# Rescheduled start-up and first two phases, a split first load, and evenly split output matmuls in the last phases

A Trainium2 kernel in raw Bass, reviewed for correctness before it was run.

## The reference

~~~python
import numpy as np
import jax
import jax.numpy as jnp
def _softmax(x, axis=-1):
    return jax.nn.softmax(x, axis=axis)
def _gelu(x):
    return jax.nn.gelu(x, approximate=True)
def _silu(x):
    return jax.nn.silu(x)
def _sigmoid(x):
    return jax.nn.sigmoid(x)
def _layernorm(x, axis=-1, eps=1e-05):
    m = jnp.mean(x, axis=axis, keepdims=True)
    v = jnp.var(x, axis=axis, keepdims=True)
    return (x - m) / jnp.sqrt(v + eps)
def _scatter_add(tgt, idx, src, axis=0):
    return tgt.at[idx].add(src)
def _segment_sum(src, seg, n):
    return jax.ops.segment_sum(src, seg, n)
kernel_name = 'mk_conv_seq_d1_conv_nchw512_r2_243efe'
def setup_inputs(seed: int=0):
    np.random.seed(seed)
    _w = jnp.asarray
    def _rec_inputs():
        import jax
        import jax.numpy as jnp
        _gk = jax.random.key(seed)
        x = -9.26e-05 + 0.9999 * jax.random.normal(jax.random.fold_in(_gk, 1), (32, 256, 48, 48), jnp.float32)
        return x
    x = _rec_inputs()
    def _L0_conv_setup():
        import jax, jax.numpy as jnp
        import numpy as np
        G = 32
        EPS = 1e-05
        N_ITER = 10
        def isqrt_newton_schulz(A, num_iters):
            B, dim, _ = A.shape
            normA = jnp.linalg.norm(A.reshape(B, -1), axis=1)[:, None, None]
            Y = A / normA
            I = jnp.eye(dim, dtype=A.dtype)[None]
            Z = jnp.broadcast_to(I, A.shape)
            for _ in range(num_iters):
                T = 0.5 * (3.0 * I - Z @ Y)
                Y = Y @ T
                Z = T @ Z
            return Z / jnp.sqrt(normA)
        key = jax.random.key(seed)
        kx, kw, kb = jax.random.split(key, 3)
        x = jax.random.normal(kx, (32, 256, 48, 48), dtype=jnp.float32)
        weight1 = jnp.eye(G, dtype=jnp.float32)[None] + 0.01 * jax.random.normal(kw, (1, G, G), dtype=jnp.float32)
        bias1 = 0.01 * jax.random.normal(kb, (1, G, 1), dtype=jnp.float32)
        return {'x': x, 'weight1': weight1, 'bias1': bias1}
    _L0_conv_all = _L0_conv_setup()
    _L0_conv_in = {k: v for k, v in _L0_conv_all.items() if k in ('weight1', 'bias1')}
    del _L0_conv_all
    return {'x': x, 'L0_conv_weight1': _L0_conv_in['weight1'], 'L0_conv_bias1': _L0_conv_in['bias1']}
def reference(x, L0_conv_weight1, L0_conv_bias1):
    import jax
    import jax.numpy as jnp
    def _L0_conv_ref(x, weight1, bias1):
        import jax, jax.numpy as jnp
        import numpy as np
        G = 32
        EPS = 1e-05
        N_ITER = 10
        def isqrt_newton_schulz(A, num_iters):
            B, dim, _ = A.shape
            normA = jnp.linalg.norm(A.reshape(B, -1), axis=1)[:, None, None]
            Y = A / normA
            I = jnp.eye(dim, dtype=A.dtype)[None]
            Z = jnp.broadcast_to(I, A.shape)
            for _ in range(num_iters):
                T = 0.5 * (3.0 * I - Z @ Y)
                Y = Y @ T
                Z = T @ Z
            return Z / jnp.sqrt(normA)
        N, C, H, W = x.shape
        x1 = x.reshape(N, C // G, G, H, W).transpose(0, 2, 1, 3, 4).reshape(N, G, -1)
        mean = x1.mean(-1, keepdims=True)
        xc = x1 - mean
        M = xc.shape[2]
        cov = xc @ xc.transpose(0, 2, 1) / M + EPS * jnp.eye(G, dtype=x.dtype)
        decorr = isqrt_newton_schulz(cov, N_ITER)
        y = weight1 @ decorr @ xc + bias1
        return y.reshape(N, G, C // G, H, W).transpose(0, 2, 1, 3, 4).reshape(N, C, H, W)
    def _gn(v, G=32, eps=1e-05):
        B_, C_, H_, W_ = v.shape
        g = v.reshape(B_, G, C_ // G, H_, W_)
        m = jnp.mean(g, axis=(2, 3, 4), keepdims=True)
        s = jnp.var(g, axis=(2, 3, 4), keepdims=True)
        return ((g - m) / jnp.sqrt(s + eps)).reshape(v.shape)
    def _ln_c(v, eps=1e-06):
        m = jnp.mean(v, axis=1, keepdims=True)
        s = jnp.var(v, axis=1, keepdims=True)
        return (v - m) / jnp.sqrt(s + eps)
    def _ln_t(v, eps=1e-05):
        m = jnp.mean(v, axis=-1, keepdims=True)
        s = jnp.var(v, axis=-1, keepdims=True)
        return (v - m) / jnp.sqrt(s + eps)
    def _to_tokens(v):
        B_, C_, H_, W_ = v.shape
        return v.reshape(B_, C_, H_ * W_).transpose(0, 2, 1)
    def _from_tokens(t, like):
        B_, C_, H_, W_ = like.shape
        return t.transpose(0, 2, 1).reshape(B_, C_, H_, W_)
    x = _L0_conv_ref(x, L0_conv_weight1, L0_conv_bias1)
    return x
_drawn_inputs = setup_inputs
def setup_inputs(seed=0):
    import zlib
    import numpy as np
    out = dict(_drawn_inputs(seed))
    spreads = {}
    factors = {'L0_conv_bias1': 5.583}
    for name, (base, spread) in spreads.items():
        noise = np.random.default_rng([zlib.crc32(name.encode()), seed]).standard_normal(out[name].shape)
        drawn = base * np.exp(spread * noise) if base else spread * noise
        out[name] = jnp.asarray(drawn.astype(out[name].dtype))
    for name, factor in factors.items():
        out[name] = (out[name] * factor).astype(out[name].dtype)
    return out
~~~

## The kernel before

This version passed the check below.

~~~python
from contextlib import ExitStack
import concourse.bass as bass
from concourse import mybir
FP32 = mybir.dt.float32
FP32R = mybir.dt.float32r
ALU = mybir.AluOpType
ACT = mybir.ActivationFunctionType
AX = mybir.AxisListType
IMAGES, CHANNELS, PIXELS = 32, 256, 48 * 48
G = 32
P = 128
BLOCKS = P // G
HALVES = CHANNELS // P
SAMPLES = CHANNELS // G * PIXELS
EPS = 1e-5
NEWTON = 10
PAIR = 2
PAIRS = IMAGES // PAIR
SLOTS = 8
PERIOD = SLOTS // PAIR
Q = PAIR * G
SHIFT_PIXELS = PIXELS // 2
PIECES = 3
PIECE = PIXELS // PIECES
IMAGE_PIECES = HALVES * PIECES
PIECE_BLOCKS = PIECE // P
ACT_HIGH = (2, 4)
SHIFT_AT = 1
CENTRE_PARTS = 2
RESTS = HALVES * CENTRE_PARTS
PLAIN = 2
BANK = 512
GATHER, NORM, NEXT_0 = 0, 1, 2
FOLD = NEXT_0 + 1 + 2 * (NEWTON - 1)
SPREAD = FOLD + 1
STEPS = SPREAD + 1
ASIDE = NEXT_0 + 4
EXTRA = [int(ASIDE <= t < ASIDE + 4) for t in range(STEPS)]
DVE_OPS = [m + e for m, e in zip([4, 5] + [1] * (STEPS - 3) + [2], EXTRA)]
DVE_TOTAL = sum(DVE_OPS)
PLACES = [1, 2] + list(range(4, STEPS + 2))
FLAT = PAIR * IMAGE_PIECES
STEP_AT = {place: t for t, place in enumerate(PLACES)}
assert PLACES[-1] == 2 * FLAT
BULK = [["S5"], ["T"], ["T"], [("S", 0)], ["T", "T"], [("S", 1), "T"],
        ["T", "T"], ["T"], [("S", 3)], ["T", "T"], ["E"], ["T", "T"],
        ["S5"], ["T", "T"], [("S", 0)], ["T", "T"], [("S", 1)], ["T", "T"],
        ["T"], ["T"], [("S", 3)], ["T", "T"], ["E"], ["T", "T"]]
C_COV, C_REST, C_OUTER, C_NORM = 0, G, G + RESTS, 2 * G + RESTS
C_PRODUCT, C_NEXT, C_SPREAD, C_OFFSET = 0, 2 * Q, 2 * Q, 0
def dve_after(step):
    return sum(DVE_OPS[:step + 1])
def dve_needed(step):
    return dve_after(step - 1) - EXTRA[step - 1]
def whiten(nc, x, weight, bias, out):
    x_v = x.rearrange("n (h p) a b -> n p h (a b)", h=HALVES)
    out_v = out.rearrange("n (h p) a b -> n p h (a b)", h=HALVES)
    ctx = ExitStack()
    with ctx:
        def sb(name, shape, dt=FP32):
            return ctx.enter_context(nc.sbuf_tensor(name, shape, dt))
        def pb(name, shape):
            return ctx.enter_context(nc.psum_tensor(name, shape, FP32))
        def sem(name):
            return ctx.enter_context(nc.semaphore(name))
        xs = [sb(f"image{i}", [P, HALVES, PIXELS]) for i in range(SLOTS)]
        xt = [sb(f"transposed{i}", [P, PIECE]) for i in range(PIECES)]
        with ExitStack() as early:
            whole = [early.enter_context(nc.sbuf_tensor(f"whole{i}", [P, 2, PIECE], FP32)) for i in range(IMAGE_PIECES)]
        parts = [sb(f"parts{i}", [P, 2, PIECE], FP32R) for i in range(IMAGE_PIECES)]
        junk = sb("junk", [P, SHIFT_PIXELS], mybir.dt.bfloat16)
        eye = sb("eye", [P, P])
        eye_col = sb("eye_col", [P, G])
        mean_col = sb("mean_col", [P, G])
        shift_mat = sb("shift_mat", [P, P])
        blocks = sb("blocks", [P, BLOCKS, G])
        pick = sb("pick", [Q, PAIR, BLOCKS, G])
        eps_eye = sb("eps_eye", [Q, G])
        blocks2 = sb("blocks2", [Q, PAIR, G])
        eye15 = sb("eye15", [Q, 2, Q])
        w_nat = sb("w_nat", [P, G])
        w_t = sb("w_t", [P, G])
        b_col = sb("b_col", [P, 1])
        shift_sum = sb("shift_sum", [P, 2])
        shift = sb("shift", [P, 2])
        masked = sb("masked", [P, 2, BLOCKS, G])
        stats = sb("stats", [P, 2, PAIR, 2 * G + RESTS])
        d_col = sb("d_col", [Q, 1])
        d_mask = sb("d_mask", [Q, PAIR])
        outer = sb("outer", [Q, G])
        cov = sb("cov", [Q, G])
        cov_sq = sb("cov_sq", [Q, G])
        col_all = sb("col", [P, 11])
        yz_all = sb("yz", [P, 2, Q])
        tu_all = sb("tu", [P, 2, Q])
        col, yz, tu = col_all[0:Q, :], yz_all[0:Q], tu_all[0:Q]
        folded = sb("folded", [Q, BLOCKS, G])
        apply_w = sb("apply_w", [P, 2, PAIR, BLOCKS, G])
        y_bias = sb("y_bias", [P, 2, PAIR])
        credits = sb("credits", [P, 24])
        ROW, ROOT, RECIP, TWICE, HALF_RN, HALF_ROOT, RECIP2, QUOTIENT, RSQ = (col[:, i:i + 1] for i in range(9))
        cov_ps = pb("cov_ps", [P, 2, BANK])
        y_ps = pb("y_ps", [P, 2, 2 * BANK])
        chain_ps = pb("chain_ps", [P, BANK])
        shift_ps = pb("shift_ps", [P, BANK])
        consts_in = sem("consts_in")
        loaded = [[sem(f"loaded{i}_{h}") for h in range(HALVES)] for i in range(SLOTS)]
        stored = [[sem(f"stored{i}_{h}") for h in range(HALVES)] for i in range(SLOTS)]
        eye_ready = sem("eye_ready")
        setup_pool = sem("setup_pool")
        setup_dve = sem("setup_dve")
        shift_mat_ready = sem("shift_mat_ready")
        consts_ready = sem("consts_ready")
        summed = sem("summed")
        shift_ready = sem("shift_ready")
        shift_copied = sem("shift_copied")
        centred = sem("centred")
        transposed = sem("transposed")
        high_dve = sem("high_dve")
        high_act = sem("high_act")
        low_ready = sem("low_ready")
        cov_done = sem("cov_done")
        cov_read = sem("cov_read")
        stats_ready = sem("stats_ready")
        chain_pe = sem("chain_pe")
        chain_dve = sem("chain_dve")
        chain_act = sem("chain_act")
        y_done = sem("y_done")
        y_read = sem("y_read")
        block = ctx.enter_context(nc.Block())
        def exists(r, c):
            return not isinstance(r, int) or 0 <= c < PAIRS
        def image(r, c, i):
            return PAIR * PERIOD * r + PAIR * c + i
        def slot_of(c, i):
            return PAIR * (c % PERIOD) + i
        def later(c, i, d):
            return c + (i + d) // PAIR, (i + d) % PAIR
        def plain(r, c):
            return isinstance(r, int) and c < PLAIN
        def split_piece(r, c, i, q):
            return IMAGE_PIECES * (image(r, c, i) - PAIR * PLAIN) + q
        def high_of(r, c, i, q, writer):
            mine = [p for p in range(IMAGE_PIECES) if (p in ACT_HIGH) == (writer == "act")]
            return len(mine) * (image(r, c, i) - PAIR * PLAIN) + mine.index(q) + 1
        def places(r, c):
            for f in range(FLAT):
                for m in range(2):
                    if f == 0 and m == 0:
                        t, pair = STEP_AT[2 * FLAT], c - 2
                    else:
                        t, pair = STEP_AT.get(2 * f + m), c - 1
                    yield f, m, t if exists(r, pair) else None, pair
        def output_at(c, f):
            pair, flat = (c - 2, f - 1) if f else (c - 3, FLAT - 1)
            return pair, flat // IMAGE_PIECES, flat % IMAGE_PIECES
        def phases(eng, phase):
            steady = (PAIRS - 3) // PERIOD
            for c in range(3):
                phase(0, c)
            with eng.Fori(0, steady) as r:
                for c in range(3, 3 + PERIOD):
                    phase(r, c)
            for c in range(3 + PERIOD * steady, PAIRS + 3):
                phase(0, c)
        def by_piece(r, c, i):
            return isinstance(r, int) and (c, i) == (PAIRS - 1, PAIR - 1)
        @block.sync
        def _(sp):
            for n in range(SLOTS):
                for h in range(HALVES):
                    sp.dma_start(xs[n][:, h, :], x_v[n, :, h, :]).then_inc(loaded[n][h], 16)
                if n == PAIR - 1:
                    for b in range(BLOCKS):
                        sp.dma_start(w_nat[G * b:G * (b + 1), :], weight[0]).then_inc(consts_in, 16)
                        sp.dma_start(b_col[G * b:G * (b + 1), :], bias[0]).then_inc(consts_in, 16)
            with sp.Fori(0, IMAGES // SLOTS - 1) as r:
                for n in range(SLOTS):
                    for h in range(HALVES):
                        sp.wait_ge(stored[n][h], 16 * r + 16)
                        sp.dma_start(xs[n][:, h, :], x_v[bass.ds(SLOTS * r + SLOTS + n, 1), :, h, :].rearrange("o p s -> p (o s)")).then_inc(loaded[n][h], 16)
        @block.gpsimd
        def _(pool):
            nc.gpsimd.memset(eye[:], 0.0).then_inc(setup_pool, 1)
            pool.wait_ge(setup_pool, 1)
            nc.gpsimd.affine_select(out=eye[:], in_=eye[:], compare_op=ALU.not_equal, fill=1.0, base=0,
                                    pattern=[[-1, P]], channel_multiplier=1).then_inc(eye_ready, 1)
            with pool.Fori(0, IMAGES - PAIR * PLAIN) as n:
                highs = {True: 0, False: 0}
                for q in range(IMAGE_PIECES):
                    by_act = q in ACT_HIGH
                    highs[by_act] += 1
                    if by_act:
                        pool.wait_ge(high_act, len(ACT_HIGH) * n + highs[True])
                    else:
                        pool.wait_ge(high_dve, (IMAGE_PIECES - len(ACT_HIGH)) * n + highs[False])
                    nc.gpsimd.tensor_tensor(parts[q][:, 1, :], xt[q % PIECES][:], parts[q][:, 0, :].bitcast(FP32),
                                            ALU.subtract).then_inc(low_ready, 1)
        @block.scalar
        def _(act):
            def sum_shift(r, c, i):
                n = image(r, c, i)
                act.wait_ge(loaded[slot_of(c, i)][0], 16 * (r + c // PERIOD) + 16)
                nc.scalar.activation(junk[:], xs[slot_of(c, i)][:, 0, 0:SHIFT_PIXELS], ACT.Identity,
                                     accum_out=shift_sum[:, i:i + 1]).then_inc(summed, 1)
            def centre(r, c, i, k):
                n = image(r, c, i)
                h, o = k // CENTRE_PARTS, k % CENTRE_PARTS * (PIXELS // CENTRE_PARTS)
                if k == 0:
                    act.wait_ge(shift_ready, n + 1)
                    nc.scalar.copy(shift[:, i:i + 1], shift_ps[:, 0:1]).then_inc(shift_copied, 1)
                    act.wait_ge(shift_copied, n + 1 + 1)
                part = xs[slot_of(c, i)][:, h, o:o + PIXELS // CENTRE_PARTS]
                act.wait_ge(loaded[slot_of(c, i)][h], 16 * (r + c // PERIOD) + 16)
                nc.scalar.activation(part, part, ACT.Identity, bias=shift[:, i:i + 1],
                                     accum_out=stats[:, c % 2, i, 2 * G + k:2 * G + k + 1]).then_inc(centred, 1)
            def high(r, c, i, q):
                act.wait_ge(transposed, 2 * (IMAGE_PIECES * image(r, c, i) + q) + 2)
                act.wait_ge(cov_done, IMAGE_PIECES * image(r, c, i) + q + 1)
                nc.scalar.copy(parts[q][:, 0, :], xt[q % PIECES][:]).then_inc(high_act, 1)
            def output(r, c, i, q):
                m = IMAGE_PIECES * image(r, c, i) + q
                h, o = q // PIECES, q % PIECES * PIECE
                if i == 0 and q == 0:
                    act.wait_ge(chain_dve, DVE_TOTAL * (PERIOD * r + c) + DVE_TOTAL)
                act.wait_ge(y_done, m + 1)
                slot = xs[slot_of(c, i)]
                nc.scalar.activation(slot[:, h, o:o + PIECE], y_ps[:, q % 2, 0:PIECE], ACT.Identity,
                                     bias=y_bias[:, c % 2, i:i + 1]).then_inc(y_read, 1)
                if by_piece(r, c, i):
                    act.wait_ge(y_read, m + 1 + 2)
                    act.dma_start(out_v[image(r, c, i), :, h, o:o + PIECE], slot[:, h, o:o + PIECE]).then_inc(
                        stored[slot_of(c, i)][h], 16)
                elif q % PIECES == PIECES - 1:
                    act.wait_ge(y_read, m + 1 + 2)
                    n = image(r, c, i)
                    dst = out_v[n, :, h, :] if isinstance(n, int) else out_v[bass.ds(n, 1), :, h, :].rearrange("o p s -> p (o s)")
                    act.dma_start(dst, slot[:, h, :]).then_inc(stored[slot_of(c, i)][h], 16)
            def root(r, c, half):
                s = PERIOD * r + c
                if half:
                    act.wait_ge(chain_dve, DVE_TOTAL * s + dve_after(NORM))
                    nc.scalar.activation(HALF_ROOT, HALF_RN, ACT.Sqrt, scale=0.5).then_inc(chain_act, 1)
                else:
                    act.wait_ge(chain_pe, STEPS * s + NORM + 1)
                    nc.scalar.activation(ROOT, chain_ps[0:Q, C_NORM:C_NORM + 1], ACT.Sqrt).then_inc(chain_act, 1)
            def phase(r, c):
                for f in range(FLAT):
                    i, q = f // IMAGE_PIECES, f % IMAGE_PIECES
                    if f in (1, 2) and exists(r, c - 1):
                        root(r, c - 1, f == 2)
                    done = output_at(c, f)
                    if exists(r, done[0]):
                        output(r, *done)
                    following, ahead = later(c, i, 1), later(c, i, 2)
                    for p in ACT_HIGH:
                        if q == p + 1 and exists(r, following[0]) and not plain(r, following[0]):
                            high(r, *following, p)
                    if exists(r, ahead[0]):
                        if q == 0:
                            sum_shift(r, *ahead)
                        elif q <= RESTS:
                            centre(r, *ahead, q - 1)
            for i in range(PAIR):
                sum_shift(0, 0, i)
                for k in range(RESTS):
                    centre(0, 0, i, k)
            phases(act, phase)
            for n in range(SLOTS):
                for h in range(HALVES):
                    stores = IMAGES // SLOTS + (PIECES - 1 if n == SLOTS - 1 else 0)
                    act.wait_ge(stored[n][h], 16 * stores)
        @block.vector
        def _(dve):
            done = [0]
            def then(ins):
                done[0] += 1
                ins.then_inc(setup_dve, 1)
                dve.wait_ge(setup_dve, done[0])
            dve.wait_ge(eye_ready, 1)
            for b in range(BLOCKS):
                rows = slice(G * b, G * (b + 1))
                then(nc.vector.tensor_copy(eye_col[rows, :], eye[rows, rows]))
            for b in range(BLOCKS):
                then(nc.vector.tensor_scalar(shift_mat[:, G * b:G * (b + 1)], eye_col[:],
                                             -1.0 / (BLOCKS * SHIFT_PIXELS), None, ALU.mult))
            nc.vector.memset(credits[:, 0:1], 0.0).then_inc(shift_copied, 1)
            nc.vector.memset(credits[:, 1:2], 0.0).then_inc(shift_mat_ready, 1)
            for padded in (col_all, yz_all, blocks):
                then(nc.vector.memset(padded[:], 0.0))
            then(nc.vector.memset(tu_all[:], 0.0))
            for b in range(BLOCKS):
                then(nc.vector.memset(blocks[G * b:G * (b + 1), b, :], 1.0))
            then(nc.vector.tensor_scalar(mean_col[:], eye_col[:], 1.0 / SAMPLES, None, ALU.mult))
            then(nc.vector.tensor_scalar(eps_eye[:], eye_col[0:Q, :], EPS, None, ALU.mult))
            for b in range(BLOCKS):
                for i in range(PAIR):
                    then(nc.vector.tensor_copy(pick[:, i, b, :], eye[0:Q, G * i:G * (i + 1)]))
            then(nc.vector.tensor_scalar(blocks2[:], blocks[0:Q, 0:PAIR, :], 2.0, None, ALU.mult))
            for m in range(2):
                then(nc.vector.tensor_scalar(eye15[:, m, :], eye[0:Q, 0:Q], 1.5, None, ALU.mult))
            ahead = [stats_ready] + [cov_read, y_read] * 2 + [cov_done] * IMAGE_PIECES + [low_ready] * PIECES
            for i, free in enumerate(ahead):
                nc.vector.memset(credits[:, 2 + i:3 + i], 0.0).then_inc(free, 1)
            nc.vector.memset(credits[:, 2 + len(ahead):3 + len(ahead)], 0.0).then_inc(consts_ready, 1)
            def transpose(r, c, i, k):
                q, part = k // 2, k % 2
                h, o = q // PIECES, q % PIECES
                a = PIECE // 2 * part
                z = a + PIECE // 2
                of_half = PIECE * o + a
                if of_half % (PIXELS // CENTRE_PARTS) == 0:
                    dve.wait_ge(centred, RESTS * image(r, c, i) + CENTRE_PARTS * h + of_half // (PIXELS // CENTRE_PARTS) + 1)
                if plain(r, c):
                    if part == 0:
                        dve.wait_ge(cov_done, IMAGE_PIECES * image(r, c, i) + q + 1)
                    dst = whole[q][:, 0, a:z]
                else:
                    if part == 0:
                        dve.wait_ge(low_ready, split_piece(r, c, i, q) + 1)
                    dst = xt[o][:, a:z]
                nc.vector.transpose(dst, xs[slot_of(c, i)][:, h, of_half:of_half + PIECE // 2]).then_inc(transposed, 1)
            def high(r, c, i, q):
                m = IMAGE_PIECES * image(r, c, i) + q
                dve.wait_ge(transposed, 2 * m + 2)
                dve.wait_ge(cov_done, m + 1)
                nc.vector.tensor_copy(parts[q][:, 0, :], xt[q % PIECES][:]).then_inc(high_dve, 1)
            def covariance_out(r, c, i):
                n = image(r, c, i)
                dve.wait_ge(cov_done, IMAGE_PIECES * (n + 1) + IMAGE_PIECES)
                dve.wait_ge(stats_ready, n + 1)
                kinds = 1 if plain(r, c) else 2
                nc.vector.tensor_tensor(masked[:, 0:kinds],
                                        cov_ps[:, i, 0:kinds * P].rearrange("p (m b g) -> p m b g", m=kinds, b=BLOCKS),
                                        blocks[:].unsqueeze(1).to_broadcast([P, kinds, BLOCKS, G]), ALU.mult).then_inc(cov_read, 1)
                dve.wait_ge(cov_read, n + 1 + 2)
                nc.vector.tensor_reduce(stats[:, c % 2, i, 0:kinds * G].rearrange("p (m g) -> p m g", m=kinds),
                                        masked[:, 0:kinds].rearrange("p m b g -> p m g b"),
                                        AX.X, ALU.add).then_inc(stats_ready, 1)
            def diagonal(dst, src, n, rows, count):
                return nc.vector.tensor_tensor(
                    dst, src.unsqueeze(2).to_broadcast([rows, n, count, G]),
                    blocks[0:rows, 0:count, :].unsqueeze(1).to_broadcast([rows, n, count, G]), ALU.mult)
            def chain(r, c, t):
                s = PERIOD * r + c
                at = [dve_after(t - 1) if t else 0]
                dve.wait_ge(chain_pe, STEPS * s + t + 1)
                def link(ins):
                    at[0] += 1
                    ins.then_inc(chain_dve, 1)
                    dve.wait_ge(chain_dve, DVE_TOTAL * s + at[0])
                product = chain_ps[0:Q, C_PRODUCT:C_PRODUCT + 2 * Q].rearrange("p (m g) -> p m g", m=2)
                following = chain_ps[0:Q, C_NEXT:C_NEXT + 2 * Q].rearrange("p (m g) -> p m g", m=2)
                if t == GATHER:
                    link(nc.vector.tensor_reduce(d_col[:], chain_ps[0:Q, C_REST:C_REST + RESTS], AX.X, ALU.add))
                    link(nc.vector.scalar_tensor_tensor(out=outer[:], in0=chain_ps[0:Q, C_OUTER:C_OUTER + G],
                                                        scalar=d_col[:, 0:1], in1=eps_eye[:],
                                                        op0=ALU.mult, op1=ALU.subtract))
                    link(nc.vector.scalar_tensor_tensor(out=cov[:], in0=chain_ps[0:Q, C_COV:C_COV + G], scalar=1.0,
                                                        in1=outer[:], op0=ALU.mult, op1=ALU.subtract))
                    link(nc.vector.scalar_tensor_tensor(out=cov_sq[:], in0=cov[:], scalar=1.0, in1=cov[:],
                                                        op0=ALU.mult, op1=ALU.mult, accum_out=ROW))
                elif t == NORM:
                    dve.wait_ge(chain_act, 2 * s + 1)
                    link(nc.vector.reciprocal(RECIP, ROOT))
                    link(nc.vector.scalar_tensor_tensor(out=TWICE, in0=chain_ps[0:Q, C_NORM:C_NORM + 1], scalar=RECIP,
                                                        in1=ROOT, op0=ALU.mult, op1=ALU.add))
                    link(nc.vector.reciprocal(HALF_RN, TWICE))
                    link(nc.vector.scalar_tensor_tensor(
                        out=yz[:, 0, :].rearrange("p (b g) -> p b g", b=PAIR),
                        in0=cov[:].unsqueeze(1).to_broadcast([Q, PAIR, G]), scalar=HALF_RN, in1=blocks2[:],
                        op0=ALU.mult, op1=ALU.mult))
                    link(nc.vector.scalar_tensor_tensor(
                        out=yz[:, 1, :], in0=yz[:, 0, :], scalar=-0.5, in1=eye15[:, 0, :], op0=ALU.mult, op1=ALU.add))
                elif t == NEXT_0:
                    link(nc.vector.tensor_copy(yz[:, 0, :], following[:, 0, :]))
                elif t < FOLD and (t - NEXT_0) % 2 == 1:
                    first = 1 if t == FOLD - 2 else 0
                    link(nc.vector.scalar_tensor_tensor(out=tu[:, first:2], in0=product[:, first:2], scalar=-0.5,
                                                        in1=eye15[:, first:2], op0=ALU.mult, op1=ALU.add))
                elif t < FOLD:
                    first = 1 if t == FOLD - 1 else 0
                    link(nc.vector.tensor_copy(yz[:, first:2], following[:, first:2]))
                elif t == FOLD:
                    link(nc.vector.tensor_scalar(
                        folded[:], chain_ps[0:Q, C_PRODUCT:C_PRODUCT + G].unsqueeze(1).to_broadcast([Q, BLOCKS, G]),
                        RSQ, None, ALU.mult))
                else:
                    if exists(r, c - 2):
                        dve.wait_ge(y_read, IMAGE_PIECES * image(r, c - 1, 0) + 2)
                    spread = chain_ps[:, C_SPREAD:C_SPREAD + PAIR * G].rearrange("p (i g) -> p i g", i=PAIR)
                    link(diagonal(apply_w[:, c % 2], spread, PAIR, P, BLOCKS))
                    link(nc.vector.tensor_scalar(y_bias[:, c % 2, :], chain_ps[:, C_OFFSET:C_OFFSET + PAIR], -1.0,
                                                 b_col[:, 0:1], ALU.mult, ALU.add))
                if t == ASIDE:
                    link(nc.vector.tensor_scalar(d_mask[:], blocks[0:Q, 0:PAIR, 0], d_col[:, 0:1], None, ALU.mult))
                elif t == ASIDE + 1:
                    dve.wait_ge(chain_act, 2 * s + 2)
                    link(nc.vector.reciprocal(RECIP2, HALF_ROOT))
                elif t == ASIDE + 2:
                    link(nc.vector.tensor_scalar(QUOTIENT, RECIP2, HALF_RN, 0.5, ALU.mult, ALU.mult))
                elif t == ASIDE + 3:
                    link(nc.vector.tensor_tensor(RSQ, QUOTIENT, HALF_ROOT, ALU.add))
            def phase(r, c):
                halves_done = 0
                for f, m, t, pair in places(r, c):
                    i, q = f // IMAGE_PIECES, f % IMAGE_PIECES
                    if t is not None:
                        chain(r, pair, t)
                    if q == m == 0:
                        halves_done = 0
                    following = later(c, i, 1)
                    for work in BULK[2 * f + m]:
                        if work == "E":
                            if exists(r, c):
                                covariance_out(r, c, i)
                        elif work == "S5":
                            if exists(r, c) and not plain(r, c):
                                high(r, c, i, IMAGE_PIECES - 1)
                        elif exists(r, following[0]):
                            if work == "T":
                                transpose(r, *following, halves_done)
                                halves_done += 1
                            elif not plain(r, following[0]):
                                high(r, *following, work[1])
            for k in range(2 * IMAGE_PIECES):
                transpose(0, 0, 0, k)
            dve.wait_ge(consts_in, 16 * 2 * BLOCKS)
            then(nc.vector.transpose(w_t[:], w_nat[:]))
            phases(dve, phase)
        @block.tensor
        def _(pe):
            def shift_of(r, c, i):
                n = image(r, c, i)
                pe.wait_ge(summed, n + 1)
                pe.wait_ge(shift_copied, n + 1)
                nc.tensor.matmul(shift_ps[:, 0:1], shift_mat[:], shift_sum[:, i:i + 1],
                                 start=True, stop=True).then_inc(shift_ready, 1)
            def chain(r, c, t):
                s = PERIOD * r + c
                if t == GATHER:
                    pe.wait_ge(stats_ready, PAIR * s + PAIR + 1)
                    if exists(r, c - 1):
                        pe.wait_ge(chain_dve, DVE_TOTAL * s)
                    for i in range(PAIR):
                        rows = slice(G * i, G * (i + 1))
                        squares, crossed, rests = (stats[:, c % 2, i, G * m:min(G * (m + 1), 2 * G + RESTS)] for m in range(3))
                        sums = chain_ps[rows, C_COV:C_COV + G]
                        nc.tensor.matmul(sums, mean_col[:], squares, start=True, stop=plain(r, c))
                        if not plain(r, c):
                            nc.tensor.matmul(sums, mean_col[:], crossed, start=False, stop=False)
                            nc.tensor.matmul(sums, crossed, mean_col[:], start=False, stop=True)
                        nc.tensor.matmul(chain_ps[rows, C_REST:C_REST + RESTS], mean_col[:], rests, start=True, stop=True)
                        for h in range(RESTS):
                            ins = nc.tensor.matmul(chain_ps[rows, C_OUTER:C_OUTER + G],
                                                   rests[:, h:h + 1].to_broadcast([P, G]), mean_col[:],
                                                   start=h == 0, stop=h == RESTS - 1)
                    ins.then_inc(chain_pe, 1)
                    return
                pe.wait_ge(chain_dve, DVE_TOTAL * s + dve_needed(t))
                y_d, z_d = yz_all[:, 0, :], yz_all[:, 1, :]
                if t == NORM:
                    ins = nc.tensor.matmul(chain_ps[0:Q, C_NORM:C_NORM + 1], blocks[:, 0:PAIR, :].rearrange("p b g -> p (b g)"),
                                           col_all[:, 0:1], start=True, stop=True)
                elif t == NEXT_0:
                    ins = nc.tensor.matmul(chain_ps[0:Q, C_NEXT:C_NEXT + Q], y_d, z_d, start=True, stop=True)
                elif t < FOLD and (t - NEXT_0) % 2 == 1:
                    if t != FOLD - 2:
                        nc.tensor.matmul(chain_ps[0:Q, C_PRODUCT:C_PRODUCT + Q], z_d, y_d, start=True, stop=True)
                    ins = nc.tensor.matmul(chain_ps[0:Q, C_PRODUCT + Q:C_PRODUCT + 2 * Q], y_d, z_d, start=True, stop=True)
                elif t < FOLD:
                    if t != FOLD - 1:
                        nc.tensor.matmul(chain_ps[0:Q, C_NEXT:C_NEXT + Q], y_d, tu_all[:, 0, :], start=True, stop=True)
                    ins = nc.tensor.matmul(chain_ps[0:Q, C_NEXT + Q:C_NEXT + 2 * Q], z_d, tu_all[:, 1, :], start=True, stop=True)
                elif t == FOLD:
                    ins = nc.tensor.matmul(chain_ps[0:Q, C_PRODUCT:C_PRODUCT + G], z_d, w_t[:], start=True, stop=True)
                else:
                    for i in range(PAIR):
                        at = C_SPREAD + G * i
                        nc.tensor.matmul(chain_ps[:, at:at + G], pick[:, i, :, :].rearrange("p b g -> p (b g)"),
                                         folded[:, 0, :], start=True, stop=True)
                    ins = nc.tensor.matmul(chain_ps[:, C_OFFSET:C_OFFSET + PAIR],
                                           folded[:].rearrange("p b g -> p (b g)"), d_mask[:],
                                           start=True, stop=True)
                ins.then_inc(chain_pe, 1)
            def covariance(r, c, i, q):
                n = image(r, c, i)
                if q == 0:
                    pe.wait_ge(cov_read, n + 1)
                if plain(r, c):
                    pe.wait_ge(transposed, 2 * (IMAGE_PIECES * n + q) + 2)
                else:
                    pe.wait_ge(low_ready, split_piece(r, c, i, q) + PIECES + 1)
                for b in range(PIECE_BLOCKS):
                    if plain(r, c):
                        left = right = whole[q][:, 0, P * b:P * (b + 1)]
                    else:
                        both = parts[q][:, :, P * b:P * (b + 1)]
                        left, right = both[:, 0, :], both
                    ins = nc.tensor.matmul(cov_ps[:, i, 0:P if plain(r, c) else 2 * P], left, right, start=q == 0 and b == 0,
                                           stop=q == IMAGE_PIECES - 1 and b == PIECE_BLOCKS - 1)
                ins.then_inc(cov_done, 1)
            def output(r, c, i, q, part):
                if part == 0:
                    if i == 0 and q == 0:
                        pe.wait_ge(chain_dve, DVE_TOTAL * (PERIOD * r + c) + DVE_TOTAL)
                    pe.wait_ge(y_read, IMAGE_PIECES * image(r, c, i) + q + 1)
                h, o = q // PIECES, q % PIECES * PIECE
                a, z = ((BANK, PIECE), (0, BANK))[part]
                ins = nc.tensor.matmul(y_ps[:, q % 2, a:z], apply_w[:, c % 2, i, :, :].rearrange("p b g -> p (b g)"),
                                       xs[slot_of(c, i)][:, h, o + a:o + z], start=True, stop=True)
                if part == 1:
                    ins.then_inc(y_done, 1)
            def phase(r, c):
                for f, m, t, pair in places(r, c):
                    i, q = f // IMAGE_PIECES, f % IMAGE_PIECES
                    if m == 0 and exists(r, c):
                        covariance(r, c, i, q)
                    done = output_at(c, f)
                    if exists(r, done[0]):
                        output(r, *done, m)
                    if t is not None:
                        chain(r, pair, t)
                    ahead = later(c, i, 2)
                    if m == 1 and q == SHIFT_AT and exists(r, ahead[0]):
                        shift_of(r, *ahead)
            pe.wait_ge(shift_mat_ready, 1)
            for i in range(PAIR):
                shift_of(0, 0, i)
            pe.wait_ge(consts_ready, 1)
            phases(pe, phase)
def kernel(x, L0_conv_weight1, L0_conv_bias1):
    import numpy as np
    import concourse.bacc as bacc
    from concourse.bass_utils import run_bass_kernel_spmd
    nc = bacc.Bacc("TRN2", target_bir_lowering=False, num_devices=1)
    arrays = {"x": np.ascontiguousarray(x), "weight1": np.ascontiguousarray(L0_conv_weight1),
              "bias1": np.ascontiguousarray(L0_conv_bias1)}
    ins = [nc.dram_tensor(name, a.shape, mybir.dt.from_np(a.dtype), kind="ExternalInput").ap()
           for name, a in arrays.items()]
    out = nc.dram_tensor("y", arrays["x"].shape, FP32, kind="ExternalOutput").ap()
    whiten(nc, *ins, out)
    return run_bass_kernel_spmd(nc, [arrays], core_ids=[0]).results[0]["y"]
~~~

## The change

The change shortens the head and tail of the pipeline. Half 0 of the first image is loaded in two parts so that its shift sum can begin earlier, and several of the vector engine's constants are built after the first transposes. In the two plain phases the transposes, shift sums and centring follow tables of their own, and each piece's covariance is made in two halves. In the draining phases each 768-column output piece is split into two matmuls of 384 columns, one per PSUM bank, in place of 512 and 256.

~~~diff
--- before.py
+++ after.py
@@ -45,8 +45,16 @@
 BULK = [["S5"], ["T"], ["T"], [("S", 0)], ["T", "T"], [("S", 1), "T"],
         ["T", "T"], ["T"], [("S", 3)], ["T", "T"], ["E"], ["T", "T"],
         ["S5"], ["T", "T"], [("S", 0)], ["T", "T"], [("S", 1)], ["T", "T"],
         ["T"], ["T"], [("S", 3)], ["T", "T"], ["E"], ["T", "T"]]
+BULK_PLAIN = [[]] + [["T"]] * 10 + [["E", "T", "T"],
+              [], ["T"], ["T"], ["T", ("S", 0)], ["T"], ["T", ("S", 1)],
+              ["T"], ["T"], ["T"], ["T", ("S", 3)], ["T"], ["E", "T", "T"]]
+FILL_SCALAR = {(0, 0): [(2, "sum")], (0, 1): [(2, (0, 1))], (0, 2): [(2, (2, 3))], (0, 3): [(3, "sum")],
+               (1, 0): [(3, (0,))], (1, 1): [(3, (1,))], (1, 2): [(3, (2,))], (1, 3): [(3, (3,))],
+               (1, 4): [(4, "sum")], (1, 5): [(4, (0, 1))], (1, 6): [(4, (2,))], (1, 7): [(4, (3,))],
+               (1, 9): [(5, "sum")], (1, 10): [(5, (0, 1))], (1, 11): [(5, (2, 3))]}
+FILL_SHIFT = {(0, 3): 1, (0, 8): 2, (1, 0): 3, (1, 5): 4, (1, 10): 5}
 C_COV, C_REST, C_OUTER, C_NORM = 0, G, G + RESTS, 2 * G + RESTS
 C_PRODUCT, C_NEXT, C_SPREAD, C_OFFSET = 0, 2 * Q, 2 * Q, 0
 def dve_after(step):
     return sum(DVE_OPS[:step + 1])
@@ -99,12 +107,13 @@
         y_bias = sb("y_bias", [P, 2, PAIR])
         credits = sb("credits", [P, 24])
         ROW, ROOT, RECIP, TWICE, HALF_RN, HALF_ROOT, RECIP2, QUOTIENT, RSQ = (col[:, i:i + 1] for i in range(9))
         cov_ps = pb("cov_ps", [P, 2, BANK])
-        y_ps = pb("y_ps", [P, 2, 2 * BANK])
+        y_ps = pb("y_ps", [P, 2, 2, BANK])
         chain_ps = pb("chain_ps", [P, BANK])
         shift_ps = pb("shift_ps", [P, BANK])
         consts_in = sem("consts_in")
+        first_in = sem("first_in")
         loaded = [[sem(f"loaded{i}_{h}") for h in range(HALVES)] for i in range(SLOTS)]
         stored = [[sem(f"stored{i}_{h}") for h in range(HALVES)] for i in range(SLOTS)]
         eye_ready = sem("eye_ready")
         setup_pool = sem("setup_pool")
@@ -162,15 +171,21 @@
                 for c in range(3, 3 + PERIOD):
                     phase(r, c)
             for c in range(3 + PERIOD * steady, PAIRS + 3):
                 phase(0, c)
+        def evenly(r, c):
+            return isinstance(r, int) and c >= PAIRS
         def by_piece(r, c, i):
             return isinstance(r, int) and (c, i) == (PAIRS - 1, PAIR - 1)
         @block.sync
         def _(sp):
             for n in range(SLOTS):
                 for h in range(HALVES):
-                    sp.dma_start(xs[n][:, h, :], x_v[n, :, h, :]).then_inc(loaded[n][h], 16)
+                    a = 0
+                    if n == h == 0:
+                        a = SHIFT_PIXELS
+                        sp.dma_start(xs[n][:, h, 0:a], x_v[n, :, h, 0:a]).then_inc(first_in, 16)
+                    sp.dma_start(xs[n][:, h, a:], x_v[n, :, h, a:]).then_inc(loaded[n][h], 16)
                 if n == PAIR - 1:
                     for b in range(BLOCKS):
                         sp.dma_start(w_nat[G * b:G * (b + 1), :], weight[0]).then_inc(consts_in, 16)
                         sp.dma_start(b_col[G * b:G * (b + 1), :], bias[0]).then_inc(consts_in, 16)
@@ -199,9 +214,12 @@
         @block.scalar
         def _(act):
             def sum_shift(r, c, i):
                 n = image(r, c, i)
-                act.wait_ge(loaded[slot_of(c, i)][0], 16 * (r + c // PERIOD) + 16)
+                if isinstance(n, int) and n == 0:
+                    act.wait_ge(first_in, 16)
+                else:
+                    act.wait_ge(loaded[slot_of(c, i)][0], 16 * (r + c // PERIOD) + 16)
                 nc.scalar.activation(junk[:], xs[slot_of(c, i)][:, 0, 0:SHIFT_PIXELS], ACT.Identity,
                                      accum_out=shift_sum[:, i:i + 1]).then_inc(summed, 1)
             def centre(r, c, i, k):
                 n = image(r, c, i)
@@ -210,23 +228,30 @@
                     act.wait_ge(shift_ready, n + 1)
                     nc.scalar.copy(shift[:, i:i + 1], shift_ps[:, 0:1]).then_inc(shift_copied, 1)
                     act.wait_ge(shift_copied, n + 1 + 1)
                 part = xs[slot_of(c, i)][:, h, o:o + PIXELS // CENTRE_PARTS]
-                act.wait_ge(loaded[slot_of(c, i)][h], 16 * (r + c // PERIOD) + 16)
+                if not (isinstance(n, int) and n == k == 0):
+                    act.wait_ge(loaded[slot_of(c, i)][h], 16 * (r + c // PERIOD) + 16)
                 nc.scalar.activation(part, part, ACT.Identity, bias=shift[:, i:i + 1],
                                      accum_out=stats[:, c % 2, i, 2 * G + k:2 * G + k + 1]).then_inc(centred, 1)
             def high(r, c, i, q):
                 act.wait_ge(transposed, 2 * (IMAGE_PIECES * image(r, c, i) + q) + 2)
                 act.wait_ge(cov_done, IMAGE_PIECES * image(r, c, i) + q + 1)
                 nc.scalar.copy(parts[q][:, 0, :], xt[q % PIECES][:]).then_inc(high_act, 1)
-            def output(r, c, i, q):
+            def output(r, c, i, q, even):
                 m = IMAGE_PIECES * image(r, c, i) + q
                 h, o = q // PIECES, q % PIECES * PIECE
                 if i == 0 and q == 0:
                     act.wait_ge(chain_dve, DVE_TOTAL * (PERIOD * r + c) + DVE_TOTAL)
                 act.wait_ge(y_done, m + 1)
                 slot = xs[slot_of(c, i)]
-                nc.scalar.activation(slot[:, h, o:o + PIECE], y_ps[:, q % 2, 0:PIECE], ACT.Identity,
+                if even:
+                    src = y_ps[:, q % 2, :, 0:PIECE // 2]
+                    dst = slot[:, h, o:o + PIECE].rearrange("p (t s) -> p t s", t=2)
+                else:
+                    src = y_ps[:, q % 2].rearrange("p t s -> p (t s)")[:, 0:PIECE]
+                    dst = slot[:, h, o:o + PIECE]
+                nc.scalar.activation(dst, src, ACT.Identity,
                                      bias=y_bias[:, c % 2, i:i + 1]).then_inc(y_read, 1)
                 if by_piece(r, c, i):
                     act.wait_ge(y_read, m + 1 + 2)
                     act.dma_start(out_v[image(r, c, i), :, h, o:o + PIECE], slot[:, h, o:o + PIECE]).then_inc(
@@ -250,14 +275,21 @@
                     if f in (1, 2) and exists(r, c - 1):
                         root(r, c - 1, f == 2)
                     done = output_at(c, f)
                     if exists(r, done[0]):
-                        output(r, *done)
+                        output(r, *done, evenly(r, c))
                     following, ahead = later(c, i, 1), later(c, i, 2)
                     for p in ACT_HIGH:
                         if q == p + 1 and exists(r, following[0]) and not plain(r, following[0]):
                             high(r, *following, p)
-                    if exists(r, ahead[0]):
+                    if plain(r, c):
+                        for n, what in FILL_SCALAR.get((c, f), []):
+                            if what == "sum":
+                                sum_shift(0, n // PAIR, n % PAIR)
+                            else:
+                                for k in what:
+                                    centre(0, n // PAIR, n % PAIR, k)
+                    elif exists(r, ahead[0]):
                         if q == 0:
                             sum_shift(r, *ahead)
                         elif q <= RESTS:
                             centre(r, *ahead, q - 1)
@@ -283,27 +315,17 @@
                 then(nc.vector.tensor_copy(eye_col[rows, :], eye[rows, rows]))
             for b in range(BLOCKS):
                 then(nc.vector.tensor_scalar(shift_mat[:, G * b:G * (b + 1)], eye_col[:],
                                              -1.0 / (BLOCKS * SHIFT_PIXELS), None, ALU.mult))
-            nc.vector.memset(credits[:, 0:1], 0.0).then_inc(shift_copied, 1)
-            nc.vector.memset(credits[:, 1:2], 0.0).then_inc(shift_mat_ready, 1)
+            ahead = ([shift_copied, shift_mat_ready, stats_ready] + [cov_read, y_read] * 2 + [cov_done] * IMAGE_PIECES
+                     + [low_ready] * PIECES)
+            for i, free in enumerate(ahead):
+                nc.vector.memset(credits[:, i:i + 1], 0.0).then_inc(free, 1)
             for padded in (col_all, yz_all, blocks):
                 then(nc.vector.memset(padded[:], 0.0))
             then(nc.vector.memset(tu_all[:], 0.0))
             for b in range(BLOCKS):
                 then(nc.vector.memset(blocks[G * b:G * (b + 1), b, :], 1.0))
-            then(nc.vector.tensor_scalar(mean_col[:], eye_col[:], 1.0 / SAMPLES, None, ALU.mult))
-            then(nc.vector.tensor_scalar(eps_eye[:], eye_col[0:Q, :], EPS, None, ALU.mult))
-            for b in range(BLOCKS):
-                for i in range(PAIR):
-                    then(nc.vector.tensor_copy(pick[:, i, b, :], eye[0:Q, G * i:G * (i + 1)]))
-            then(nc.vector.tensor_scalar(blocks2[:], blocks[0:Q, 0:PAIR, :], 2.0, None, ALU.mult))
-            for m in range(2):
-                then(nc.vector.tensor_scalar(eye15[:, m, :], eye[0:Q, 0:Q], 1.5, None, ALU.mult))
-            ahead = [stats_ready] + [cov_read, y_read] * 2 + [cov_done] * IMAGE_PIECES + [low_ready] * PIECES
-            for i, free in enumerate(ahead):
-                nc.vector.memset(credits[:, 2 + i:3 + i], 0.0).then_inc(free, 1)
-            nc.vector.memset(credits[:, 2 + len(ahead):3 + len(ahead)], 0.0).then_inc(consts_ready, 1)
             def transpose(r, c, i, k):
                 q, part = k // 2, k % 2
                 h, o = q // PIECES, q % PIECES
                 a = PIECE // 2 * part
@@ -409,9 +431,9 @@
                         chain(r, pair, t)
                     if q == m == 0:
                         halves_done = 0
                     following = later(c, i, 1)
-                    for work in BULK[2 * f + m]:
+                    for work in (BULK_PLAIN if plain(r, c) else BULK)[2 * f + m]:
                         if work == "E":
                             if exists(r, c):
                                 covariance_out(r, c, i)
                         elif work == "S5":
@@ -424,10 +446,19 @@
                             elif not plain(r, following[0]):
                                 high(r, *following, work[1])
             for k in range(2 * IMAGE_PIECES):
                 transpose(0, 0, 0, k)
+            then(nc.vector.tensor_scalar(mean_col[:], eye_col[:], 1.0 / SAMPLES, None, ALU.mult))
+            then(nc.vector.tensor_scalar(eps_eye[:], eye_col[0:Q, :], EPS, None, ALU.mult))
+            for b in range(BLOCKS):
+                for i in range(PAIR):
+                    then(nc.vector.tensor_copy(pick[:, i, b, :], eye[0:Q, G * i:G * (i + 1)]))
+            then(nc.vector.tensor_scalar(blocks2[:], blocks[0:Q, 0:PAIR, :], 2.0, None, ALU.mult))
+            for m in range(2):
+                then(nc.vector.tensor_scalar(eye15[:, m, :], eye[0:Q, 0:Q], 1.5, None, ALU.mult))
             dve.wait_ge(consts_in, 16 * 2 * BLOCKS)
             then(nc.vector.transpose(w_t[:], w_nat[:]))
+            nc.vector.memset(credits[:, len(ahead):len(ahead) + 1], 0.0).then_inc(consts_ready, 1)
             phases(dve, phase)
         @block.tensor
         def _(pe):
             def shift_of(r, c, i):
@@ -482,53 +513,61 @@
                     ins = nc.tensor.matmul(chain_ps[:, C_OFFSET:C_OFFSET + PAIR],
                                            folded[:].rearrange("p b g -> p (b g)"), d_mask[:],
                                            start=True, stop=True)
                 ins.then_inc(chain_pe, 1)
-            def covariance(r, c, i, q):
+            def covariance(r, c, i, q, blocks_of_piece):
                 n = image(r, c, i)
-                if q == 0:
+                if q == 0 and blocks_of_piece[0] == 0:
                     pe.wait_ge(cov_read, n + 1)
                 if plain(r, c):
                     pe.wait_ge(transposed, 2 * (IMAGE_PIECES * n + q) + 2)
                 else:
                     pe.wait_ge(low_ready, split_piece(r, c, i, q) + PIECES + 1)
-                for b in range(PIECE_BLOCKS):
+                for b in blocks_of_piece:
                     if plain(r, c):
                         left = right = whole[q][:, 0, P * b:P * (b + 1)]
                     else:
                         both = parts[q][:, :, P * b:P * (b + 1)]
                         left, right = both[:, 0, :], both
                     ins = nc.tensor.matmul(cov_ps[:, i, 0:P if plain(r, c) else 2 * P], left, right, start=q == 0 and b == 0,
                                            stop=q == IMAGE_PIECES - 1 and b == PIECE_BLOCKS - 1)
-                ins.then_inc(cov_done, 1)
-            def output(r, c, i, q, part):
+                if b == PIECE_BLOCKS - 1:
+                    ins.then_inc(cov_done, 1)
+            def output(r, c, i, q, part, even):
                 if part == 0:
                     if i == 0 and q == 0:
                         pe.wait_ge(chain_dve, DVE_TOTAL * (PERIOD * r + c) + DVE_TOTAL)
                     pe.wait_ge(y_read, IMAGE_PIECES * image(r, c, i) + q + 1)
                 h, o = q // PIECES, q % PIECES * PIECE
-                a, z = ((BANK, PIECE), (0, BANK))[part]
-                ins = nc.tensor.matmul(y_ps[:, q % 2, a:z], apply_w[:, c % 2, i, :, :].rearrange("p b g -> p (b g)"),
+                bank = 1 - part
+                a, z = BANK * bank, min(BANK * (bank + 1), PIECE)
+                if even:
+                    a, z = PIECE // 2 * bank, PIECE // 2 * (bank + 1)
+                ins = nc.tensor.matmul(y_ps[:, q % 2, bank, 0:z - a], apply_w[:, c % 2, i, :, :].rearrange("p b g -> p (b g)"),
                                        xs[slot_of(c, i)][:, h, o + a:o + z], start=True, stop=True)
                 if part == 1:
                     ins.then_inc(y_done, 1)
             def phase(r, c):
                 for f, m, t, pair in places(r, c):
                     i, q = f // IMAGE_PIECES, f % IMAGE_PIECES
-                    if m == 0 and exists(r, c):
-                        covariance(r, c, i, q)
+                    if plain(r, c):
+                        covariance(r, c, i, q, range(PIECE_BLOCKS // 2 * m, PIECE_BLOCKS // 2 * (m + 1)))
+                        if m == 0 and (c, f) in FILL_SHIFT:
+                            shift_of(0, FILL_SHIFT[c, f] // PAIR, FILL_SHIFT[c, f] % PAIR)
+                    elif m == 0 and exists(r, c):
+                        covariance(r, c, i, q, range(PIECE_BLOCKS))
                     done = output_at(c, f)
                     if exists(r, done[0]):
-                        output(r, *done, m)
+                        output(r, *done, m, evenly(r, c))
+                    if (c, f, m) == (1, 0, 0):
+                        pe.wait_ge(consts_ready, 1)
                     if t is not None:
                         chain(r, pair, t)
                     ahead = later(c, i, 2)
-                    if m == 1 and q == SHIFT_AT and exists(r, ahead[0]):
+                    if m == 1 and q == SHIFT_AT and exists(r, ahead[0]) and not plain(r, c):
                         shift_of(r, *ahead)
             pe.wait_ge(shift_mat_ready, 1)
-            for i in range(PAIR):
-                shift_of(0, 0, i)
-            pe.wait_ge(consts_ready, 1)
+            shift_of(0, 0, 0)
             phases(pe, phase)
 def kernel(x, L0_conv_weight1, L0_conv_bias1):
     import numpy as np
     import concourse.bacc as bacc
~~~

## The check

The check is the build for the chip, then a run in the instruction-level simulator with its race detector on. The run must end, and the outputs must be finite and agree with the reference within bounds. The ways it can end:

A. it passes
B. a data race: two accesses to the same memory (SBUF, PSUM or DRAM) that nothing orders, a PSUM bank conflict among them
C. a semaphore race: a wait that different increments can meet, or an increment or clear that is not ordered with a wait and can change what the wait sees
D. deadlock or hang: instructions wait on each other for ever, whether the build finds the cycle, the simulator stops, or the run times out
E. NaN or inf turns up in an output or on the way
F. wrong values: finite, but they differ from the reference by more than the check allows
G. a read of memory that was never written or still holds another tile's data, or an access out of bounds
H. the build refuses the kernel: no space, an operand or instruction that the hardware rules do not allow, or a check of the builder such as low-precision accumulation
I. the chip stops the program with an error

## The review, before the run

**Start order and credits.** The tensor engine now enters phase 0 after `shift_mat_ready` and `shift_of` for image 0, without waiting for `consts_ready`. Its first covariance needs `cov_read` >= 1 and `transposed` >= 2. All 16 credit memsets precede the first transpose on the vector engine, so its own `cov_done` increments still follow the six credits. `credits` uses columns 0 to 16 of 24. Plain covariance and `shift_of` read none of the delayed constants. The first chain step is at (1, 0, 1), after `pe.wait_ge(consts_ready, 1)` at (1, 0, 0). That memset follows `mean_col`, `pick`, `eye15` and `w_t`, each closed by `then`. `blocks`, needed earlier by `covariance_out`, stays in the early part.

**Split load.** `first_in` covers columns 0:1152 of image 0, half 0, which is exactly what `sum_shift` and centre k=0 touch. Centre k=1 still waits for `loaded[0][0]`, which receives one increment of 16 as before. Later rounds count the same.

**Shift pipeline, the least trusted place.** `shift_of` runs for image 0 up front, then for images 1 to 5 at (0,3), (0,8), (1,0), (1,5), (1,10). Sums 2 to 5 are at (0,0), (0,3), (1,4), (1,9).
- `shift_of(n)` needs n+1 sums, and n earlier copies plus the credit. Scalar centres image n-1 before summing image n, so both hold.
- `shift_sum[:, i]` is rewritten only after `centre(n-2)` saw `shift_ready`. `junk` is ordered the same way.
- Image 1's centring waits for the tensor engine at (0,3), which needs only image 0's prologue transposes.
- Image 2's centring waits for (0,8), which needs image 1's k=0..5, done by vector places 1 to 6.
- Image 5 waits for place 20 and sum 5. That sum follows `high` of piece 2, which needs vector place 18 and covariance place 17. No cycle.
- Phase 2 resumes the old rule with image 6; `not plain(r, c)` prevents duplicates.

**`BULK_PLAIN`.** It has 24 entries with 12 transposes per half. k=2q sits at place 2q+1 and needs piece q's `cov_done`, which the tensor engine raises in that place before its chain step. The last two transposes follow E, which waits for all six pieces. For image 4, k=6 needs low 0 (`high` at place 15), k=8 needs low 1 (place 17), and k=10 needs low 2 (scalar at f=9). Piece 5's `high` is the `S5` opening phase 2. `high` waits for image 3's covariance of the same piece, which protects the memory `parts` shares with `whole`.

**`stats` reuse.** Image 4 writes parity 0 at (1,5), after `root` at (1,1) waited for `chain_pe` past GATHER. Safe.

**Half-piece covariance.** Blocks 0..2 and 3..5 share one accumulation group. `start` is only at q=0, b=0, and `cov_done` rises only at b=5. Matmuls between the halves go to `shift_ps` and `chain_ps`, which are other banks; the Trainium skill's PSUM page limits a `first_mm` clear to its own bank. The `cov_read` wait remains on the first half of q=0.

**Even outputs.** Both engines pass `evenly(r, c)` for the same phase c, so they agree on the split. The tensor engine writes 0:384 of both banks and scalar reads `y_ps[:, q % 2, :, 0:PIECE // 2]`, so nothing unwritten is read. `rearrange("p (t s) -> p t s", t=2)` restores column order. The uneven view flattens to the old layout. `y_read` and `y_done` counts are unchanged, also where uneven phase 15 meets even phase 16. PSUM still takes eight banks.

**Numerics.** The same sums, shifts and products are formed.

The residual doubt is a semaphore or ordering rule of the detector around the earlier credits, or a cycle in the fill tables that the trace missed.

A 90%, B 2%, C 2%, D 3%, E 0.5%, F 1%, G 0.5%, H 1%, I 0%.

Forecast: A

## The result

The version passed the check.

## Which parts matter

Each of these was run through the same check:

- the change without its part at lines 259 to 413 (from `if exists(r, ahead[0]):`) of the kernel before: passed the check

## Why

The change holds because, apart from image 0's first load with its new `first_in`, each rescheduled step still waits on the old counts, and the new tables give those waits an order without a cycle.

**Image 5's shift has the least room.** The tensor engine runs `shift_of` for image 5 at `(1, 10): 5`, which is place 20 of phase 1, and waits for six `summed` increments. The scalar engine makes the sixth at `(1, 9)`, after `high` of piece 2 of image 4. That `high` needs `transposed` >= 54, reached by k=5 at vector place 18. It also needs `cov_done` >= 27, raised by the second half of image 3's piece 2 at place 17. Both come before place 20.

One trip earlier would hang (worked out, not run). At `(1, 9)` `shift_of` would stand ahead of the tensor engine's chain step in place 18 and wait for the scalar sum. The scalar engine, at `high` ahead of that sum, would wait for vector's k=5. Vector's chain step of place 18, ahead of k=5, would wait for the tensor engine's chain step, which stands behind `shift_of`.

**Transposes against covariance halves.** `whole[q]` is rewritten only after `dve.wait_ge(cov_done, ...)` for piece q. With `if b == PIECE_BLOCKS - 1:` a piece still gives one increment. Without that test each piece would give two, and a transpose could overwrite columns still to be multiplied (not run).

**`stats`.** Image 4 shares parity 0 with image 0. Its first centring is at `(1, 5)`, after `root` at f=1 waited for `chain_pe` past GATHER. Its `shift_ready` wait gives the same order, since `shift_of` for image 4 stands at place 10, behind GATHER on the tensor engine.

**Late constants.** They and the `consts_ready` memset stand ahead of vector's phases. GATHER of pair 0 also waits for `stats_ready` >= 3, from two `covariance_out` calls later in vector's program. So the order holds twice over. Early credits keep `cov_done` and `low_ready` at the old starting values.

**Split load.** Each of the two DMAs has its own semaphore. `first_in` covers 0:1152, the range read by `sum_shift` and centring part 0. Part 1 still waits for `loaded[0][0]`. Had both DMAs raised `loaded[0][0]`, a count of 16 could have been made up from both, a hazard that the Trainium skill's DMA page describes.

**Even outputs.** Tensor and scalar engines both take `evenly(r, c)` from the phase, also at (16, 0), where the output belongs to pair 13. Had the scalar engine alone tested the pair instead, it would read 0:512 of a bank of which only 0:384 was fresh, giving finite wrong values (not run).

**What the run with a part left out shows.** It put back the old scalar order, the old set-up block and plain `BULK`, and kept `FILL_SHIFT`, the half pieces, the even outputs, the split load and the late constants. It passed, so these do not depend on the new scalar and vector tables. Under the old scalar order sum 5 comes at f=6, so `FILL_SHIFT` had more room on that side. In that version the constants were built twice and `consts_ready` was raised twice, so its pass rests on the later `stats_ready` order for the second build.

The runs do not isolate any single wait, and they give no time, so the gain sought is not shown.

## On a chip

No chip run is shown, so the pass leaves timing and chip behaviour open, including whether the shorter head and tail save time. The Trainium skill's PSUM page says that two engines on one bank and quadrant at once raise an error; in `y_ps` the code keeps them apart with `y_done` and `y_read`, and that rests on the code alone.

## The review in hindsight

The forecast was right. The step that decided it was tracing image 5: "That sum follows `high` of piece 2, which needs vector place 18 and covariance place 17. No cycle." It placed the three engines in code order and found the tensor engine's wait at place 20 behind everything the sum needs.

Two things were left unsaid. The review named the shift pipeline as least trusted but did not work out its margin, which is a single trip: `(1, 9)` would have closed a cycle through vector's chain step of place 18. The late constants were credited to `consts_ready` alone, although the `stats_ready` wait before GATHER orders them as well. Neither point changes the conclusion.

## What to carry to other kernels

When work moves between places of a hand-ordered pipeline, write down for each new wait which instruction raises it and what stands ahead of that instruction on its own engine, chain steps included. When a unit of work is cut in two, check that its semaphore still rises once per unit, on the last part, or that its waits count the parts. When one load becomes two DMAs, give each its own semaphore or wait for the total of both, since increments from two DMAs in flight on one semaphore can meet a wait for a part of that total before the first has landed.
